# A change to a kernel

A Trainium2 kernel in raw Bass. Each change is traced through the code before it is run; then its result is given, and at the end why.

## The inputs

From the reference program:

~~~python
kernel_name = 'mk_macaron_d1_jaxref_r8_8bfac5'
~~~

The reference program's inputs, by name, type and shape:

~~~text
L0_attn_x: float32 [2, 1024, 128]
L0_attn_W_attn: float32 [128, 384]
L0_attn_b_attn: float32 [384]
L0_attn_W_proj: float32 [128, 128]
L0_attn_b_proj: float32 [128]
L0_attn_score_gain: float32 []
L0_ffn_gate_w: float32 [128, 8]
L0_ffn_gate_bias: float32 [8]
L0_ffn_w_gate: float32 [8, 128, 64]
L0_ffn_w_up: float32 [8, 128, 64]
L0_ffn_w_down: float32 [8, 64, 128]
L0_ffn_sw_gate: float32 [128, 128]
L0_ffn_sw_up: float32 [128, 128]
L0_ffn_sw_down: float32 [128, 128]
~~~

## The kernel

This version passes the check below. Parts that the changes do not touch are left out, as marked.

~~~python
from contextlib import ExitStack
import concourse.bass as bass
from concourse import mybir
F32 = mybir.dt.float32
BF16 = mybir.dt.bfloat16
ALU = mybir.AluOpType
ACT = mybir.ActivationFunctionType
P = 128
B, T, C = 2, 1024, 128
N_HEAD = 16
D = C // N_HEAD
N = B * T
NT = N // P
SPAN = 512
NSPAN = N // SPAN
TPS = SPAN // P
E, I = 8, 64
# ... lines 18 to 20 left out
PARTS = 3
KROWS = PARTS * PARTS * D
G = 4
NQUAD = B * N_HEAD // G
QPB = NQUAD // B
NB = T // P
# ... lines 27 to 33 stand in the diff
    main, extra = ROUNDS[r]
    out = [(main, main * P, main * P)]
# ... lines 36 to 47 left out
class Chain:
    def __init__(self, engine, sem):
        self.engine, self.sem, self.n = engine, sem, 0
    def __call__(self, instruction):
        self.n += 1
        instruction.then_inc(self.sem, 1)
        self.engine.wait_ge(self.sem, self.n)
def build(nc, x_in, w_attn, b_attn, w_proj, b_proj, score_gain, gate_w, gate_bias,
          w_gate, w_up, w_down, sw_gate, sw_up, sw_down, out):
    ctx = ExitStack()
    with ctx:
        def sb(name, shape, dt=F32):
            return ctx.enter_context(nc.sbuf_tensor(name, shape, dt))
        def sem(name):
            return ctx.enter_context(nc.semaphore(name))
        m = type("Memory", (), {})()
        m.X = sb("X", [P, NT, C])
        m.xnT = sb("xnT", [P, N])
# ... lines 66 to 70 left out
        m.gw = sb("gw", [P, 32])
        m.gb = sb("gb", [P, E])
        m.bqk = sb("bqk", [P, 2])
# ... lines 74 to 85 stand in the diff
        m.table = sb("table", [P, 1])
        m.spread = sb("spread", [P, QUARTERS, B, N_HEAD * D])
# ... lines 88 to 91 left out
        m.arena = sb("arena", [P, 29 * 1024])
        m.psum = [ctx.enter_context(nc.psum_tensor(f"bank{i}", [P, 2 * SPAN], F32)) for i in range(4)]
# ... lines 94 to 109 stand in the diff
        self.flat, self.at = m.arena, 0
    def take(self, n, dt=F32):
        words = n if dt == F32 else n // 2
        view = self.flat[:, self.at:self.at + words]
        self.at += words
        assert self.at <= self.flat.shape[1], self.at
        return view if dt == F32 else view.bitcast(dt)
# ... lines 117 to 123 stand in the diff
    with nc.Block() as block:
        @block.sync
        def _(sp):
            for i in range(NSPAN):
                t = slice(i * TPS, (i + 1) * TPS)
                sp.dma_start(m.X[:, t, :], x_v[:, t, :]).then_inc(x_loaded[i], 16)
            sp.dma_start(m.WU[:, 0:E * I].rearrange("h (e i) -> h e i", e=E),
                         w_up.rearrange("e h i -> h e i")).then_inc(m.weights_loaded, 16)
            sp.dma_start(m.WD[:, 0:NCH, :], w_down.rearrange("(c e) i h -> (e i) c h", e=E // NCH))\
# ... lines 133 to 144 stand in the diff
            act.dma_start(m.WA[:, :], w_attn).then_inc(m.weights_loaded, 16)
            act.dma_start(m.WP[:, :], w_proj).then_inc(m.weights_loaded, 16)
            for n in range(2):
                act.dma_start(m.bqk[:, n:n + 1], b_attn[n * C:(n + 1) * C].rearrange("(p a) -> p a", a=1))\
                    .then_inc(m.weights_loaded, 16)
            act.dma_start(m.bv[:, :], row(b_attn[2 * C:3 * C]).to_broadcast([P, C])).then_inc(m.weights_loaded, 16)
            act.dma_start(m.bp[:, :], row(b_proj).to_broadcast([P, C])).then_inc(m.weights_loaded, 16)
            act.dma_start(m.gain[:, :], score_gain.to_broadcast([P, 1])).then_inc(m.weights_loaded, 16)
        @block.gpsimd
        def _(pool):
            nc.gpsimd.memset(m.gw[:, :], 0.0).then_inc(gw_zeroed, 1)
            nc.gpsimd.memset(m.eps[:, :], EPS).then_inc(made, 1)
            nc.gpsimd.memset(m.ident[:, :], 0.0).then_inc(made, 1)
# ... lines 158 to 170 left out
        def _(dve):
            for i in range(NSPAN):
                dve.wait_ge(x_loaded[i], 16)
                span_stats(nc, m, i, stats_ready)
                span_moments(nc, m, dve, i, stats_ready)
def attention_constants(nc, m, sem, pool):
    zeroed, made = sem("operands_zeroed"), sem("attention_constants")
# ... lines 178 to 180 left out
    nc.gpsimd.memset(m.ones_rows[:, :], 0.0).then_inc(made, 1)
# ... lines 182 to 187 stand in the diff
    link(nc.gpsimd.memset(m.ones_rows[:, 2 * D:3 * D], 1.0))
# ... lines 189 to 195 stand in the diff
            d = m.masks[:, r, col:col + P]
            last = nc.gpsimd.affine_select(out=d, in_=d, compare_op=ALU.is_ge, fill=0.0, base=0,
                                           pattern=[[1, P]], channel_multiplier=-1)
    link(last)
def span_stats(nc, m, i, stats_ready):
    for k in range(TPS):
        t = bass.ds(i * TPS + k, 1)
        last = nc.vector.bn_stats(m.stats[:, t, :].rearrange("p a k -> p (a k)"),
                                  m.X[:, t, :].rearrange("p a c -> p (a c)"))
    last.then_inc(stats_ready, 1)
def span_moments(nc, m, dve, i, stats_ready):
    dve.wait_ge(stats_ready, i + 1)
    for t in range(i * TPS, (i + 1) * TPS):
        nc.vector.bn_aggr(m.mv[:, t, :], m.stats[:, t, :])
def layer_norm(nc, m, sem, tag, a, banks):
    s = type("Norm", (), {})()
    s.xn = a.take(NT * C).rearrange("p (n c) -> p n c", n=NT)
    s.std = a.take(NT)
# ... lines 214 to 228 stand in the diff
    act.wait_ge(s.xt_ready, i + 1)
    nc.scalar.activation(m.xnT[:, i * SPAN:(i + 1) * SPAN], s.banks[i % 2], ACT.Copy).then_inc(s.xnT_ready, 1)
def norm_transpose(nc, m, s, pe, i):
    if i >= 2:
# ... lines 233 to 239 stand in the diff
    a = Arena(m)
    b = m.psum
    s = layer_norm(nc, m, sem, tag, a, [b[0][:, 0:SPAN], b[1][:, 0:SPAN]])
    tile8 = lambda k=E: a.take(NT * k).rearrange("p (n e) -> p n e", n=NT)
    score, kept, rank, weight, rest = (tile8() for _ in range(5))
    gsum, grank = (tile8(E // 2) for _ in range(2))
    won = a.take(NT * E * (E - 1)).rearrange("p (n e d) -> p n e d", n=NT, e=E)
    gwon = a.take(NT * (E // 2) * (E // 2 - 1)).rearrange("p (n e d) -> p n e d", n=NT, e=E // 2)
    exT = a.take(SPAN)
    wsum, winv = a.take(NT), a.take(NT)
    parts = a.take(NT * PARTS * E, BF16).rearrange("p (n k e) -> p n k e", n=NT, k=PARTS)
    wT = a.take(N, BF16)
# ... lines 252 to 258 left out
    parts_ready, wt_ready = sem(tag + "_parts_ready"), sem(tag + "_wt_ready")
    wT_zeroed, wT_ready = sem(tag + "_wT_zeroed"), sem(tag + "_wT_ready")
    gate_ready, up_ready, spread_ready = sem(tag + "_gate"), sem(tag + "_up"), sem(tag + "_spread")
# ... lines 262 to 264 left out
    yt_ready, x_added = sem(tag + "_yt"), sem(tag + "_x")
    stats_ready, stored = sem(tag + "_stats"), sem(tag + "_stored")
    gate_ps = [b[0][:, 0:SPAN], b[0][:, SPAN:]]
    up_ps = [b[1][:, 0:SPAN], b[1][:, SPAN:]]
# ... lines 269 to 275 stand in the diff
            def down(i, c, first):
# ... lines 277 to 290 left out
            def products(i, c, again):
                x = m.xnT[:, bass.ds(i * SPAN, SPAN)]
                if again:
                    pe.wait_ge(silu_ready, i * HCH + USED[c])
                nc.tensor.matmul(gate_ps[c % 2], m.WG[:, c * P:(c + 1) * P], x, start=True, stop=True)\
                    .then_inc(gate_ready, 1)
                if again:
                    pe.wait_ge(prod_ready, i * HCH + USED[c])
                nc.tensor.matmul(up_ps[c % 2], m.WU[:, c * P:(c + 1) * P], x, start=True, stop=True)\
                    .then_inc(up_ready, 1)
            def spread(i, c, again):
                if again:
                    pe.wait_ge(hid_ready, i * NCH + (c - 1))
# ... lines 304 to 309 stand in the diff
                    if again:
# ... lines 311 to 316 stand in the diff
                        down(i - 1, NCH, False)
                    if c == 1 and not first:
                        turn_back(i)
            for i in range(NSPAN):
# ... lines 321 to 344 stand in the diff
            turn_back(NSPAN)
        @block.scalar
        def _(act):
# ... lines 348 to 352 left out
            nc.scalar.activation(exT, logit_ps, ACT.Sigmoid).then_inc(exT_ready, 1)
# ... lines 354 to 366 stand in the diff
                    nc.scalar.activation(silu[:, c % 2, :], gate_ps[c % 2], ACT.Silu).then_inc(silu_ready, 1)
                    if c == 0 and not first:
                        take_out(i)
            span(0, True)
            with act.Fori(1, NSPAN) as i:
                span(i, False)
            take_out(NSPAN)
            if out is None:
                nc.scalar.activation(m.table[:, :], m.eps[:, :], ACT.Sqrt)
        if out is not None:
            @block.sync
            def _(sp):
                out_v = out.rearrange("b (n p) c -> p (b n) c", p=P)
                for i in range(NSPAN):
                    t = slice(i * TPS, (i + 1) * TPS)
                    sp.wait_ge(x_added, i + 1)
                    sp.dma_start(out_v[:, t, :], m.X[:, t, :]).then_inc(stored, 16)
# ... lines 384 to 389 stand in the diff
                beside(nc, m, sem, pool)
        @block.vector
# ... lines 392 to 397 stand in the diff
                last = nc.vector.tensor_tensor(score[:, j * TPS:(j + 1) * TPS, :], ex[:, j],
                                               m.gb[:, :].unsqueeze(1).to_broadcast([P, TPS, E]), ALU.add)
            link(last)
            def count_better(v, won, rank, n):
                for d in range(1, n):
                    nc.vector.tensor_tensor(won[:, :, d:n, d - 1], v[:, :, 0:n - d], v[:, :, d:n], ALU.is_ge)
# ... lines 404 to 426 stand in the diff
                nc.vector.tensor_tensor(xs, back_ps, xs, ALU.add).then_inc(x_added, 1)
                if out is None:
                    dve.wait_ge(x_added, n)
                    span_stats(nc, m, n - 1, stats_ready)
            def span(i, first):
                for c in range(HCH):
# ... lines 433 to 435 left out
                    nc.vector.tensor_tensor(h, silu[:, c % 2, :], up_ps[c % 2], ALU.mult).then_inc(prod_ready, 1)
                    if c < NCH:
# ... lines 438 to 443 stand in the diff
            with dve.Fori(1, NSPAN) as i:
# ... lines 445 to 451 left out
def load_quad(nc, m, sp, q_dram, k_dram, q, buf):
    rows = lambda v, lo, hi: v[bass.ds(q * G, G), lo * D:hi * D, :].rearrange("h r t -> r h t")
    for turn in range(PARTS):
        at = turn * PARTS
        sp.dma_start(m.Q[buf][at * D:(at + PARTS) * D, :, :], rows(q_dram, 0, PARTS)).then_inc(m.qk_loaded[buf], 16)
        for lo, hi in ((turn, PARTS), (0, turn)):
            if lo < hi:
                sp.dma_start(m.K[buf][at * D:(at + hi - lo) * D, :, :], rows(k_dram, lo, hi))\
                    .then_inc(m.qk_loaded[buf], 16)
                at += hi - lo
LOAD_DMAS = 3 * PARTS - 1
def project_qkv(nc, m, sem, q_dram, k_dram):
# ... lines 464 to 466 left out
    full, rest = {w: a.take(N) for w in "qk"}, {w: a.take(N) for w in "qk"}
    parts = {w: [a.take(N, BF16) for _ in range(PARTS)] for w in "qk"}
    sign, neg, qbias = a.take(1), a.take(1), a.take(1)
    ksum, kmean = a.take(NSPAN), a.take(B)
# ... lines 471 to 477 stand in the diff
    of = lambda v, b: v[:, b * T:(b + 1) * T]
    with nc.Block() as block:
        @block.tensor
        def _(pe):
            def project(w, b, rows, read):
                n = "qk".index(w)
                for i in range(spb * b, spb * (b + 1)):
                    if b:
                        pe.wait_ge(*read)
                    nc.tensor.matmul(banks[2 * n + i % spb], m.WA[:, n * C:(n + 1) * C],
                                     m.xnT[:, i * SPAN:(i + 1) * SPAN], start=True, stop=True).then_inc(rows, 1)
# ... lines 489 to 544 left out
        def _(dve):
# ... lines 546 to 562 left out
            def v_full(b):
                for i in range(spb * b, spb * (b + 1)):
# ... lines 565 to 567 left out
                    nc.vector.tensor_tensor(m.V[:, b * QPB:(b + 1) * QPB, n0:n0 + TPS, :],
                                            qn(banks[4 + i % spb].rearrange("p (n c) -> p n c", n=TPS)),
                                            qn(m.bv[:, :].unsqueeze(1).to_broadcast([P, TPS, C])),
                                            ALU.add).then_inc(v_out, 1)
# ... lines 572 to 580 left out
            v_full(1)
# ... lines 582 to 600 stand in the diff
    wide_tile = lambda: a.take(G * T).rearrange("p (g t) -> p g t", g=G)
    half_tile = lambda: a.take(G * SPAN).rearrange("p (g t) -> p g t", g=G)
# ... lines 603 to 607 left out
    sums = a.take(T)
    tiles = m.psum[0:3]
    acc = m.psum[3]
    lower_ready, upper_ready = sem("lower_ready"), sem("upper_ready")
    relu_done, square_done = sem("relu_done"), sem("square_done")
    upper_v, upper_a = sem("upper_summed_vector"), sem("upper_summed_scalar")
    fourth_p, fourth_a = sem("fourth_gpsimd"), sem("fourth_scalar")
# ... lines 615 to 621 stand in the diff
    by_v, by_a = upper_by_vector, lambda r, g: not upper_by_vector(r, g)
    sq_p, sq_a = square_by_gpsimd, lambda r, g: not square_by_gpsimd(r, g)
    NV, NA, NP4, NA4 = all_of(by_v), all_of(by_a), all_of(sq_p), all_of(sq_a)
# ... lines 625 to 640 left out
    with nc.Block() as block:
        @block.sync
        def _(sp):
            def store(n):
                sp.wait_ge(sums_out, n)
                for g in range(G):
                    head = att_dram[bass.ds((n - 1) * G + g, 1)].rearrange("h k d t -> (h k d) t")
                    sp.dma_start(head, sums[32 * g:32 * (g + 1), :]).then_inc(sums_stored, 16)
                sp.wait_ge(sums_stored, 16 * G * n)
                sp.sem_inc(sums_free, 1)
            def body(q, buf, nth):
                if not last_quad(q):
                    if not first_quad(q):
                        sp.wait_ge(upper_ready, q * STEPS)
                    load_quad(nc, m, sp, q_dram, k_dram, q + 1, 1 - buf)
# ... lines 656 to 666 stand in the diff
                n = next(i for i, (k, rr, gg) in enumerate(order) if (rr, gg) == (r, g) and k in (kind, "both"))
# ... lines 668 to 672 left out
                at = (rr, gg)
                if k in ("lower", "both"):
                    pe.wait_ge(relu_done, qq * STEPS + steps.index(at) + 1)
                if k in ("upper", "both"):
                    if by_v(*at):
                        pe.wait_ge(upper_v, qq * NV + count(by_v, at))
# ... lines 679 to 690 left out
            def pieces(q, what, r):
                skip = P if what == "relu" else 0
                cut = [(blk, lo, hi, seq - col) for blk, col, seq in tile_blocks(r)
                       for lo, hi in bank_pieces(col + skip, col + width(blk))]
                return [(q, what, r, n == 0, n == len(cut) - 1, *c) for n, c in enumerate(cut)]
# ... lines 696 to 725 left out
            def body(q, buf, nth):
                pe.wait_ge(m.qk_loaded[buf], nth * (16 * LOAD_DMAS))
                for r, g in steps:
                    for kind in ("lower", "upper"):
                        if kind == "lower" or r < NR - 1:
                            wait_tile(q, r, g, kind)
                        fill(q, buf, r, g, kind)
# ... lines 733 to 741 stand in the diff
                for r, g in steps:
                    lo, hi = tile_low(r), T
                    before = {0: -3, 1: -2, 2: 0, 3: 1, 4: -1}[r]
                    if r in (2, 3) or not first_quad(q):
                        dve.wait_ge(relu_summed, q * NR + before + 1)
                        dve.wait_ge(square_done, (q * NR + before) * G + g + 1)
                    dve.wait_ge(lower_ready, q * STEPS + r * G + g + 1)
                    mask = masks[:, 0, 0:SPAN] if r == NR - 1 else masks[:, r, lo:hi]
                    nc.vector.scalar_tensor_tensor(Y(r, g)[:, lo - off(r):hi - off(r)],
                                                   tiles[slot["lower", r, g]][:, lo:hi], 0.0, mask,
                                                   ALU.max, ALU.mult).then_inc(relu_done, 1)
                    if by_v(r, g):
                        dve.wait_ge(upper_ready, q * STEPS + r * G + g + 1)
                        shift = -SPAN if r == NR - 1 else 0
# ... lines 756 to 764 stand in the diff
                act.wait_ge(power_summed, n * NR)
                act.wait_ge(sums_free, n)
                nc.scalar.activation(sums, acc[:, :], ACT.Copy).then_inc(sums_out, 1)
            def body(q, buf, nth):
                for r, g in steps:
# ... lines 770 to 772 left out
                    if by_a(r, g):
                        act.wait_ge(upper_ready, n)
                        shift = -SPAN if r == NR - 1 else 0
# ... lines 776 to 782 stand in the diff
                    z = Z(r, g)[:, lo:hi]
# ... lines 784 to 790 stand in the diff
                        act.wait_ge(square_done, n)
# ... lines 792 to 797 stand in the diff
                src = m.V[:, bass.ds(q, 1), :, :].rearrange("p q n (g d) -> p (q n) g d", g=G)
                nc.gpsimd.tensor_copy(Vq[:, :, :, 0:D], src).then_inc(vq_ready, 1)
            def body(q, buf, nth):
                for r, g in steps:
# ... lines 802 to 804 left out
                    if sq_p(r, g):
                        pool.wait_ge(square_done, q * STEPS + r * G + g + 1)
                        lo = tile_low(r) - off(r)
                        hi = T - off(r)
# ... lines 809 to 891 stand in the diff
def kernel(**inputs):
# ... lines 893 to 907 left out
~~~

## The check

Each version is built for the chip and then run in the instruction-level simulator with its race detector on. The run must end, and the outputs must be finite and agree with the reference within bounds. A version can fail by a data race, a semaphore race, a deadlock, NaN or inf, wrong values, a read of memory that it has not written, or a refusal by the build. The simulator fills memory that was never written with NaN and refuses most reads of bytes that still belong to an earlier tile.

## Change 1, to the kernel above

~~~diff
--- before.py
+++ after.py
@@ -27,7 +27,10 @@
 ROUNDS = [(0, None), (1, 7), (2, 6), (3, 5), (4, None)]
 NR = len(ROUNDS)
 STEPS = NR * G
-QUARTERS = P // (B * N_HEAD)
+HB = B * N_HEAD
+QUARTERS = P // HB
+QT = T // QUARTERS
+HEAD_ROW = [N_HEAD, 0]
 def width(block):
     return T - block * P
 def tile_blocks(r):
@@ -74,12 +77,15 @@
         m.bv = sb("bv", [P, C])
         m.bp = sb("bp", [P, C])
         m.gain = sb("gain", [P, 1])
+        m.ginv = sb("ginv", [P, 1])
         m.ident = sb("ident", [P, P])
         m.identb = sb("identb", [P, P], BF16)
         m.sel = sb("sel", [P, NCH * P], BF16)
         m.ones_rows = sb("ones_rows", [P, 32])
         m.V = sb("V", [P, NQUAD, NB, G * D])
-        m.upper = sb("upper", [P, NB, B * N_HEAD])
+        m.upper = sb("upper", [P, NB, (B + 2) * N_HEAD])
+        m.den = [sb(f"den{i}", [P, QT]) for i in range(B)]
+        m.low = [sb(f"low{i}", [P, QT]) for i in range(B)]
         m.stats = sb("stats", [P, NT, 6])
         m.mv = sb("mv", [P, NT, 2])
         m.eps = sb("eps", [P, 1])
@@ -94,16 +100,15 @@
         q_dram = nc.dram_tensor("q_parts", [B * N_HEAD, PARTS * D, T], BF16, kind="Internal").ap()
         k_dram = nc.dram_tensor("k_parts", [B * N_HEAD, PARTS * D, T], BF16, kind="Internal").ap()
         att_dram = nc.dram_tensor("att", [B * N_HEAD, 4, D, T], F32, kind="Internal").ap()
-        m.num_loaded = sem("num_loaded")
+        m.gate_loaded = sem("gate_loaded")
         m.weights_loaded = sem("weights_loaded")
-        m.parts_stored = [sem("parts_stored0"), sem("parts_stored1")]
+        m.parts_stored = sem("parts_stored")
         m.qk_loaded = [sem("qk_loaded0"), sem("qk_loaded1")]
         load_and_constants(nc, m, sem, x_in, w_attn, b_attn, w_proj, b_proj, score_gain, gate_w,
                            gate_bias, w_gate, w_up, w_down, sw_gate, sw_up, sw_down)
         ffn(nc, m, sem, "f1", attention_constants)
         project_qkv(nc, m, sem, q_dram, k_dram)
         attention(nc, m, sem, q_dram, k_dram, att_dram)
-        merge_heads(nc, m, sem, att_dram)
         ffn(nc, m, sem, "f2", None, out)
 class Arena:
     def __init__(self, m):
@@ -117,7 +122,7 @@
 WEIGHT_DMAS = 13
 def load_and_constants(nc, m, sem, x_in, w_attn, b_attn, w_proj, b_proj, score_gain, gate_w,
                        gate_bias, w_gate, w_up, w_down, sw_gate, sw_up, sw_down):
-    x_loaded, gate_loaded, made = [sem(f"x_loaded{i}") for i in range(NSPAN)], sem("gate_loaded"), sem("constants_made")
+    x_loaded, made = [sem(f"x_loaded{i}") for i in range(NSPAN)], sem("constants_made")
     gw_zeroed, stats_ready = sem("gw_zeroed"), sem("x_stats")
     x_v = x_in.rearrange("b (n p) c -> p (b n) c", p=P)
     row = lambda v: v.rearrange("(a n) -> a n", a=1)
@@ -133,12 +138,13 @@
                 .then_inc(m.weights_loaded, 16)
             sp.dma_start(m.WD[:, NCH, :], sw_down).then_inc(m.weights_loaded, 16)
             sp.dma_start(m.WU[:, E * I:], sw_up).then_inc(m.weights_loaded, 16)
-            sp.wait_ge(gate_loaded, 2 * 16)
         @block.scalar
         def _(act):
             act.wait_ge(gw_zeroed, 1)
-            act.dma_start(m.gw[:, 0:E], gate_w).then_inc(gate_loaded, 16)
-            act.dma_start(m.gb[:, :], row(gate_bias).to_broadcast([P, E])).then_inc(gate_loaded, 16)
+            act.dma_start(m.gw[:, 0:E], gate_w).then_inc(m.gate_loaded, 16)
+            act.dma_start(m.gb[:, :], row(gate_bias).to_broadcast([P, E])).then_inc(m.gate_loaded, 16)
+            act.wait_ge(made, 1)
+            nc.scalar.activation(m.table[:, :], m.eps[:, :], ACT.Sqrt)
             act.dma_start(m.WG[:, 0:E * I].rearrange("h (e i) -> h e i", e=E),
                           w_gate.rearrange("e h i -> h e i")).then_inc(m.weights_loaded, 16)
             act.dma_start(m.WG[:, E * I:], sw_gate).then_inc(m.weights_loaded, 16)
@@ -182,6 +188,10 @@
     nc.gpsimd.memset(m.spread[:, :, :, :], 0.0).then_inc(made, 1)
     nc.gpsimd.memset(m.Vq[:, :, :, :], 0.0).then_inc(made, 1)
     nc.gpsimd.memset(m.masks[:, :, :], 1.0).then_inc(made, 1)
+    nc.gpsimd.memset(m.upper[:, :, :], 0.0)
+    for b in range(B):
+        nc.gpsimd.memset(m.den[b][:, :], 1.0)
+        nc.gpsimd.memset(m.low[b][:, :], 0.0)
     link = Chain(pool, made)
     link.n = 4
     pool.wait_ge(made, 4)
@@ -189,7 +199,8 @@
     link(nc.gpsimd.memset(m.Vq[:, :, :, D:2 * D], 1.0))
     for n in range(QUARTERS):
         last = nc.gpsimd.affine_select(out=m.spread[:, n], in_=m.spread[:, n], compare_op=ALU.not_equal,
-                                       fill=1.0, base=-B * N_HEAD * n, pattern=[[-N_HEAD, B], [-1, N_HEAD], [0, D]],
+                                       fill=1.0, base=-HB * n - HEAD_ROW[0],
+                                       pattern=[[HEAD_ROW[0] - HEAD_ROW[1], B], [-1, N_HEAD], [0, D]],
                                        channel_multiplier=1)
     for r in range(NR - 1):
         for blk, col, seq in tile_blocks(r):
@@ -214,15 +225,22 @@
     s.rstd = a.take(NT)
     s.banks = banks
     s.std_ready, s.rstd_ready = sem(tag + "_std_ready"), sem(tag + "_rstd_ready")
+    s.xn_ready_p = sem(tag + "_xn_ready_gpsimd")
     s.xn_ready, s.xt_ready, s.xnT_ready = sem(tag + "_xn_ready"), sem(tag + "_xt_ready"), sem(tag + "_xnT_ready")
     return s
+def by_gpsimd(t):
+    return t % 2 == 1
+def norm_tiles(op, s, m, tiles, ready):
+    for t in tiles:
+        op(s.xn[:, t, :], m.X[:, t, :], m.mv[:, t, 0:1], s.rstd[:, t:t + 1], ALU.subtract, ALU.mult).then_inc(ready, 1)
 def norm_vector(nc, m, s, dve):
     dve.wait_ge(s.std_ready, 1)
     nc.vector.reciprocal(s.rstd, s.std).then_inc(s.rstd_ready, 1)
     dve.wait_ge(s.rstd_ready, 1)
-    for t in range(NT):
-        nc.vector.tensor_scalar(s.xn[:, t, :], m.X[:, t, :], m.mv[:, t, 0:1], s.rstd[:, t:t + 1],
-                                ALU.subtract, ALU.mult).then_inc(s.xn_ready, 1)
+    norm_tiles(nc.vector.tensor_scalar, s, m, [t for t in range(NT) if not by_gpsimd(t)], s.xn_ready)
+def norm_gpsimd(nc, m, s, pool):
+    pool.wait_ge(s.rstd_ready, 1)
+    norm_tiles(nc.gpsimd.tensor_scalar, s, m, [t for t in range(NT) if by_gpsimd(t)], s.xn_ready_p)
 def norm_root(nc, m, s, act):
     nc.scalar.activation(s.std, m.mv[:, :, 1], ACT.Sqrt, bias=m.eps[:, 0:1]).then_inc(s.std_ready, 1)
 def norm_take(nc, m, s, act, i):
@@ -233,7 +251,8 @@
         pe.wait_ge(s.xnT_ready, i - 1)
     for k in range(TPS):
         t = i * TPS + k
-        pe.wait_ge(s.xn_ready, t + 1)
+        share = len([n for n in range(t + 1) if by_gpsimd(n) == by_gpsimd(t)])
+        pe.wait_ge(s.xn_ready_p if by_gpsimd(t) else s.xn_ready, share)
         last = nc.tensor.transpose(s.banks[i % 2][:, k * P:(k + 1) * P], s.xn[:, t, :], m.ident[:, :])
     last.then_inc(s.xt_ready, 1)
 def ffn(nc, m, sem, tag, beside=None, out=None):
@@ -269,7 +288,7 @@
     spread_ps = [b[2][:, 0:SPAN], b[2][:, SPAN:]]
     down_ps, back_ps = b[3][:, 0:SPAN], b[3][:, SPAN:]
     logit_ps, ex_ps = b[2][:, 0:SPAN], b[2][:, SPAN:]
-    wt_ps = b[3][:, :].bitcast(BF16)
+    wt_ps = back_ps.bitcast(BF16)
     with nc.Block() as block:
         @block.tensor
         def _(pe):
@@ -304,6 +323,11 @@
                 nc.tensor.matmul(spread_ps[c % 2], m.sel[:, c * P:(c + 1) * P],
                                  wT[:, bass.ds(i * SPAN, SPAN)], start=True, stop=True)\
                     .then_inc(spread_ready, 1)
+            def turn_weights(j):
+                for k in range(TPS):
+                    last = nc.tensor.transpose(wt_ps[32 * j:32 * j + PARTS * E, k * P:(k + 1) * P],
+                                               parts[:, j * TPS + k, :, :].rearrange("p k e -> p (k e)"), m.identb[:, :])
+                last.then_inc(wt_ready, 1)
             def span(i, first):
                 for c in range(HCH):
                     again = not first or c >= 2
@@ -311,6 +335,10 @@
                         products(i, c, True)
                     if c < NCH:
                         spread(i, c, again)
+                    if first and c == 3:
+                        pe.wait_ge(parts_ready, 2)
+                        for j in range(1, NSPAN):
+                            turn_weights(j)
                     if c >= 1:
                         down(i, c - 1, first)
                     elif not first:
@@ -321,24 +349,24 @@
                 norm_transpose(nc, m, s, pe, i)
             for i in range(NSPAN):
                 pe.wait_ge(s.xnT_ready, i + 1)
+                if tag == "f1" and i == 0:
+                    pe.wait_ge(m.gate_loaded, 16 * 2)
                 last = nc.tensor.matmul(logit_ps[32 * i:32 * (i + 1), :], m.gw[:, :],
                                         m.xnT[:, i * SPAN:(i + 1) * SPAN], start=True, stop=True)
             last.then_inc(logits_ready, 1)
             if tag == "f1":
                 pe.wait_ge(m.weights_loaded, 16 * WEIGHT_DMAS)
-            products(0, 0, False)
             pe.wait_ge(exT_ready, 1)
             for k in range(TPS):
                 last = nc.tensor.transpose(ex_ps[:, k * P:(k + 1) * P], exT[:, k * P:(k + 1) * P], m.ident[:, :])
             last.then_inc(ex_ready, 1)
+            products(0, 0, False)
             products(0, 1, False)
             pe.wait_ge(parts_ready, 1)
-            for t in range(NT):
-                last = nc.tensor.transpose(wt_ps[0:PARTS * E, t * P:(t + 1) * P],
-                                           parts[:, t, :, :].rearrange("p k e -> p (k e)"), m.identb[:, :])
-            last.then_inc(wt_ready, 1)
+            turn_weights(0)
             pe.wait_ge(wT_ready, 1)
             span(0, True)
+            pe.wait_ge(wT_ready, NSPAN)
             with pe.Fori(1, NSPAN) as i:
                 span(i, False)
             down(NSPAN - 1, NCH, False)
@@ -354,13 +382,18 @@
             def take_out(n):
                 act.wait_ge(down_done, n)
                 nc.scalar.activation(yT, down_ps, ACT.Copy, scale=0.5).then_inc(y_ready, 1)
+            def take_weights(j):
+                act.wait_ge(wt_ready, j + 1)
+                nc.scalar.activation(wT[0:PARTS * E, j * SPAN:(j + 1) * SPAN], wt_ps[32 * j:32 * j + PARTS * E, 0:SPAN],
+                                     ACT.Copy).then_inc(wT_ready, 1)
             def span(i, first):
                 for c in range(HCH):
                     if first and c == 2:
                         act.wait_ge(wT_zeroed, 1)
-                        act.wait_ge(wt_ready, 1)
-                        nc.scalar.activation(wT[0:PARTS * E, :], wt_ps[0:PARTS * E, :], ACT.Copy)\
-                            .then_inc(wT_ready, 1)
+                        take_weights(0)
+                    if first and c == 4:
+                        for j in range(1, NSPAN):
+                            take_weights(j)
                     act.wait_ge(gate_ready, i * HCH + c + 1)
                     if not first or c >= 2:
                         act.wait_ge(prod_ready, i * HCH + USED[c])
@@ -384,6 +417,7 @@
                 sp.wait_ge(stored, 16 * NSPAN)
         @block.gpsimd
         def _(pool):
+            norm_gpsimd(nc, m, s, pool)
             nc.gpsimd.memset(wT.bitcast(F32), 0.0).then_inc(wT_zeroed, 1)
             if beside is not None:
                 pool.wait_ge(wT_zeroed, 1)
@@ -392,6 +426,8 @@
         def _(dve):
             link = Chain(dve, link_sem)
             norm_vector(nc, m, s, dve)
+            if tag == "f1":
+                dve.wait_ge(m.gate_loaded, 16 * 2)
             dve.wait_ge(ex_ready, 1)
             ex = ex_ps.rearrange("p (k j e) -> p j k e", j=NSPAN, k=TPS)[:, :, :, 0:E]
             for j in range(NSPAN):
@@ -404,23 +440,31 @@
                     last = nc.vector.tensor_tensor(won[:, :, 0:d, d - 1], v[:, :, n - d:n], v[:, :, 0:d], ALU.is_gt)
                 link(last)
                 link(nc.vector.tensor_reduce(rank, won, mybir.AxisListType.X, ALU.add))
-            link(nc.vector.tensor_tensor(gsum, score[:, :, 0:E:2], score[:, :, 1:E:2], ALU.add))
-            count_better(gsum, gwon, grank, E // 2)
-            for k in range(2):
-                last = nc.vector.scalar_tensor_tensor(kept[:, :, k:E:2], grank, 2.0, score[:, :, k:E:2],
-                                                      ALU.is_lt, ALU.mult)
-            link(last)
-            count_better(kept, won, rank, E)
-            link(nc.vector.scalar_tensor_tensor(weight, rank, 2.0, score, ALU.is_lt, ALU.mult))
-            link(nc.vector.tensor_reduce(wsum, weight, mybir.AxisListType.X, ALU.add))
-            link(nc.vector.tensor_scalar(wsum, wsum, 1e-20, None, ALU.add))
-            link(nc.vector.reciprocal(winv, wsum))
-            link(nc.vector.scalar_tensor_tensor(weight, weight, 2.5, winv.unsqueeze(2).to_broadcast([P, NT, E]),
-                                                ALU.mult, ALU.mult))
-            link(nc.vector.tensor_copy(parts[:, :, 0, :], weight))
-            link(nc.vector.tensor_tensor(rest, weight, parts[:, :, 0, :], ALU.subtract))
-            link(nc.vector.tensor_copy(parts[:, :, 1, :], rest))
-            nc.vector.tensor_tensor(parts[:, :, 2, :], rest, parts[:, :, 1, :], ALU.subtract).then_inc(parts_ready, 1)
+            def pick_groups(t):
+                link(nc.vector.tensor_tensor(gsum[:, t], score[:, t, 0:E:2], score[:, t, 1:E:2], ALU.add))
+                count_better(gsum[:, t], gwon[:, t], grank[:, t], E // 2)
+                for k in range(2):
+                    last = nc.vector.scalar_tensor_tensor(kept[:, t, k:E:2], grank[:, t], 2.0, score[:, t, k:E:2],
+                                                          ALU.is_lt, ALU.mult)
+                link(last)
+            def pick_experts(t):
+                count_better(kept[:, t], won[:, t], rank[:, t], E)
+                link(nc.vector.scalar_tensor_tensor(weight[:, t], rank[:, t], 2.0, score[:, t], ALU.is_lt, ALU.mult))
+            def weigh(t):
+                link(nc.vector.tensor_reduce(wsum[:, t], weight[:, t], mybir.AxisListType.X, ALU.add))
+                link(nc.vector.tensor_scalar(wsum[:, t], wsum[:, t], 1e-20, None, ALU.add))
+                link(nc.vector.reciprocal(winv[:, t], wsum[:, t]))
+                inv = winv[:, t].unsqueeze(2).to_broadcast([P, t.stop - t.start, E])
+                link(nc.vector.scalar_tensor_tensor(weight[:, t], weight[:, t], 2.5, inv, ALU.mult, ALU.mult))
+                link(nc.vector.tensor_copy(parts[:, t, 0, :], weight[:, t]))
+                link(nc.vector.tensor_tensor(rest[:, t], weight[:, t], parts[:, t, 0, :], ALU.subtract))
+                link(nc.vector.tensor_copy(parts[:, t, 1, :], rest[:, t]))
+                nc.vector.tensor_tensor(parts[:, t, 2, :], rest[:, t], parts[:, t, 1, :], ALU.subtract)\
+                    .then_inc(parts_ready, 1)
+            now, later = slice(0, TPS), slice(TPS, NT)
+            pick_groups(now)
+            pick_experts(now)
+            weigh(now)
             def add_to_x(n):
                 dve.wait_ge(yt_ready, n)
                 xs = m.X[:, bass.ds((n - 1) * TPS, TPS), :].rearrange("p n c -> p (n c)")
@@ -438,6 +482,12 @@
                         dve.wait_ge(prod_ready, i * HCH + c + 1)
                         dve.wait_ge(spread_ready, i * NCH + c + 1)
                         nc.vector.tensor_tensor(h, h, spread_ps[c % 2], ALU.mult).then_inc(hid_ready, 1)
+                    if first and c == 0:
+                        pick_groups(later)
+                    if first and c == 1:
+                        pick_experts(later)
+                    if first and c == 2:
+                        weigh(later)
                     if c == 2 and not first:
                         add_to_x(i)
             span(0, True)
@@ -471,7 +521,7 @@
     spb = NSPAN // B
     chain, sign_ready, k_done = sem("qkv_chain"), sem("sign_ready"), sem("k_with_bias")
     q_rows, k_rows, v_rows = sem("q_rows"), sem("k_rows"), sem("v_rows")
-    v_out = sem("v_out")
+    v_out, quad0_stored = sem("v_out"), sem("quad0_stored")
     full_ready = {w: sem(w + "_full") for w in "qk"}
     high, middle, rest_ready = ({w: sem(f"{w}_{n}") for w in "qk"} for n in ("high", "middle", "rest"))
     low = {w: sem(w + "_low") for w in "qk"}
@@ -582,19 +632,26 @@
             low_part(e, "k", 1)
         @block.gpsimd
         def _(pool):
+            norm_gpsimd(nc, m, s, pool)
+            pool.wait_ge(s.xn_ready, NT // 2)
+            pool.wait_ge(s.xn_ready_p, NT // 2)
+            nc.gpsimd.tensor_tensor(m.X[:, :, :], m.X[:, :, :], m.bp[:, :].unsqueeze(1).to_broadcast([P, NT, C]),
+                                    ALU.add)
             rest_part((pool.wait_ge, nc.gpsimd.tensor_tensor), "q", 1)
             low_part((pool.wait_ge, nc.gpsimd.tensor_tensor), "q", 1)
         @block.sync
         def _(sp):
-            for b in range(B):
+            def store_parts(b, h0, h1, done):
                 for n, ready in enumerate((high, middle, low)):
                     for w, dram in (("q", q_dram), ("k", k_dram)):
                         sp.wait_ge(ready[w], b + 1)
-                        rows = dram[b * N_HEAD:(b + 1) * N_HEAD, n * D:(n + 1) * D, :]
-                        sp.dma_start(rows, of(parts[w][n], b)).then_inc(m.parts_stored[b], 16)
-                if b == 0:
-                    sp.wait_ge(m.parts_stored[0], 16 * 2 * PARTS)
-                    load_quad(nc, m, sp, q_dram, k_dram, 0, 0)
+                        rows = dram[b * N_HEAD + h0:b * N_HEAD + h1, n * D:(n + 1) * D, :]
+                        sp.dma_start(rows, of(parts[w][n], b)[h0 * D:h1 * D, :]).then_inc(done, 16)
+            store_parts(0, 0, G, quad0_stored)
+            sp.wait_ge(quad0_stored, 16 * 2 * PARTS)
+            load_quad(nc, m, sp, q_dram, k_dram, 0, 0)
+            store_parts(0, G, N_HEAD, m.parts_stored)
+            store_parts(1, 0, N_HEAD, m.parts_stored)
 def attention(nc, m, sem, q_dram, k_dram, att_dram):
     a = Arena(m)
     Q, K, masks, Vq = m.Q, m.K, m.masks, m.Vq
@@ -615,7 +672,8 @@
     sums_out, sums_stored = sem("sums_out"), sem("sums_stored")
     power_summed, relu_summed = sem("power_round_summed"), sem("relu_round_summed")
     sums_free = sem("sums_free")
-    vq_ready, num_loaded = sem("vq_ready"), m.num_loaded
+    vq_ready = sem("vq_ready")
+    merge = Merge(nc, m, sem)
     steps = [(r, g) for r in range(NR) for g in range(G)]
     count = lambda who, upto, inclusive=True: sum(who(r, g) for r, g in steps[:steps.index(upto) + inclusive])
     all_of = lambda who: sum(who(r, g) for r, g in steps)
@@ -656,11 +714,11 @@
                 if not first_quad(q):
                     store(q)
             sp.sem_inc(sums_free, 1)
-            sp.wait_ge(m.parts_stored[1], 16 * 2 * PARTS)
+            sp.wait_ge(m.parts_stored, 16 * 4 * PARTS)
             quads(sp, body)
-            sp.dma_start(m.xnT[:, 0:T], att_dram[0:N_HEAD, 0, :, :]).then_inc(num_loaded, 16)
-            sp.dma_start(m.xnT[0:P - G * D, T:], att_dram[N_HEAD:B * N_HEAD - G, 0, :, :]).then_inc(num_loaded, 16)
-            store(NQUAD)
+            merge.load(sp, att_dram)
+            sp.wait_ge(sums_out, NQUAD)
+            merge.load_last_quad(sp, sums)
         @block.tensor
         def _(pe):
             def wait_tile(q, r, g, kind):
@@ -733,9 +791,16 @@
                     for piece in plan(q, r)[g]:
                         add_piece(*piece)
             quads(pe, body)
-            for what, r in (("relu", 3), ("power", 3), ("relu", 4), ("power", 4)):
+            for what, r in (("relu", 3), ("power", 3), ("relu", 4)):
                 for piece in pieces(NQUAD - 1, what, r):
                     add_piece(*piece)
+            pe.wait_ge(relu_done, NQUAD * STEPS)
+            pe.wait_ge(upper_v, NQUAD * NV)
+            pe.wait_ge(upper_a, NQUAD * NA)
+            merge.turn_upper(pe)
+            for piece in pieces(NQUAD - 1, "power", 4):
+                add_piece(*piece)
+            merge.tensor(pe, sums_out, NQUAD)
         @block.vector
         def _(dve):
             def body(q, buf, nth):
@@ -756,9 +821,10 @@
                         for blk, col, seq in tile_blocks(r):
                             src = tiles[slot["upper", r, g]][:, col + shift:col + width(blk) + shift]
                             last = nc.vector.tensor_scalar(src, src, 0.0, 0.0, ALU.max, ALU.add,
-                                                           accum_out=m.upper[:, blk, bass.ds(q * G + g, 1)])
+                                                           accum_out=m.upper[:, blk, bass.ds(q * G + g + N_HEAD, 1)])
                         last.then_inc(upper_v, 1)
             quads(dve, body)
+            merge.vector(dve)
         @block.scalar
         def _(act):
             def evacuate(n):
@@ -776,7 +842,7 @@
                         for blk, col, seq in tile_blocks(r):
                             src = tiles[slot["upper", r, g]][:, col + shift:col + width(blk) + shift]
                             last = nc.scalar.activation(src, src, ACT.Relu,
-                                                        accum_out=m.upper[:, blk, bass.ds(q * G + g, 1)])
+                                                        accum_out=m.upper[:, blk, bass.ds(q * G + g + N_HEAD, 1)])
                         last.then_inc(upper_a, 1)
                     lo = tile_low(r) - off(r)
                     hi = T - off(r)
@@ -784,7 +850,7 @@
                     if not first_quad(q):
                         act.wait_ge(power_summed, (q - 1) * NR + r + 1)
                     elif (r, g) == (0, 0):
-                        act.wait_ge(m.parts_stored[1], 16 * 2 * PARTS)
+                        act.wait_ge(m.parts_stored, 16 * 4 * PARTS)
                     act.wait_ge(relu_done, n)
                     nc.scalar.activation(z, Y(r, g)[:, lo:hi], ACT.Square).then_inc(square_done, 1)
                     if sq_a(r, g):
@@ -792,6 +858,7 @@
                         nc.scalar.activation(z, z, ACT.Square).then_inc(fourth_a, 1)
             quads(act, body)
             evacuate(NQUAD)
+            nc.scalar.activation(m.table[:, :], m.eps[:, :], ACT.Sqrt)
         @block.gpsimd
         def _(pool):
             def copy_v(q):
@@ -809,83 +876,106 @@
                         z = Z(r, g)[:, lo:hi]
                         nc.gpsimd.tensor_tensor(z, z, z, ALU.mult).then_inc(fourth_p, 1)
             copy_v(0)
-            nc.gpsimd.tensor_tensor(m.X[:, :, :], m.X[:, :, :], m.bp[:, :].unsqueeze(1).to_broadcast([P, NT, C]),
-                                    ALU.add)
             quads(pool, body)
-def merge_heads(nc, m, sem, att_dram):
-    a = Arena(m)
-    HEADS = B * N_HEAD
-    QT = T // QUARTERS
-    num = m.xnT
-    den, low, mad, rden = a.take(QT), a.take(QT), a.take(QT), a.take(QT)
-    att = a.take(N)
-    ginv = a.take(1)
-    loaded, chain = sem("merge_loaded"), sem("merge_chain")
-    upper_t, rden_ready, spread_ready = sem("upper_t"), sem("rden_ready"), sem("rden_spread")
-    att_ready, proj_ready = sem("att_ready"), sem("proj_ready")
-    x_added, stats_ready = sem("attention_added"), sem("attention_stats")
-    upper_ps = m.psum[0][:, 0:QT]
-    spread_ps = m.psum[1:3]
-    proj_ps = [m.psum[3][:, 0:SPAN], m.psum[3][:, SPAN:], m.psum[0][:, 0:SPAN], m.psum[0][:, SPAN:]]
-    with nc.Block() as block:
-        @block.sync
-        def _(sp):
+class Merge:
+    def __init__(self, nc, m, sem):
+        self.nc, self.m = nc, m
+        self.num = m.xnT
+        self.num_loaded = [sem("num_loaded0"), sem("num_loaded1")]
+        self.dmas = [2 * QUARTERS + 1, 4 * QUARTERS + 1 + G]
+        self.upper_t, self.rden_ready, self.spread_ready = sem("upper_t"), sem("rden_ready"), sem("rden_spread")
+        self.chain, self.att_ready, self.proj_ready = sem("merge_chain"), sem("att_ready"), sem("proj_ready")
+        self.x_added, self.stats_ready = sem("attention_added"), sem("attention_stats")
+        self.upper_ps = [m.psum[0][:, b * QT:(b + 1) * QT] for b in range(B)]
+        self.spread_ps = [m.psum[1], m.psum[3]]
+        self.proj_ps = [m.psum[2][:, 0:SPAN], m.psum[2][:, SPAN:], m.psum[0][:, SPAN:], m.psum[1][:, 0:SPAN]]
+    def load(self, sp, att_dram):
+        m = self.m
+        for b in range(B):
+            heads = N_HEAD if b < B - 1 else N_HEAD - G
+            v = att_dram[b * N_HEAD:b * N_HEAD + heads]
+            for k, dst in ((2, m.low[b]), (1, m.den[b])):
+                for n in range(QUARTERS):
+                    row = n * HB + HEAD_ROW[b]
+                    sp.dma_start(dst[row:row + heads, :], v[:, k, 0, n * QT:(n + 1) * QT])\
+                        .then_inc(self.num_loaded[b], 16)
+            sp.dma_start(self.num[0:heads * D, b * T:(b + 1) * T], v[:, 0, :, :]).then_inc(self.num_loaded[b], 16)
+    def load_last_quad(self, sp, sums):
+        m = self.m
+        b, first = B - 1, N_HEAD - G
+        for k, dst in ((2, m.low[b]), (1, m.den[b])):
             for n in range(QUARTERS):
-                for k, dst in ((2, low), (1, den)):
-                    sp.dma_start(dst[n * HEADS:(n + 1) * HEADS, :], att_dram[:, k, 0, n * QT:(n + 1) * QT])\
-                        .then_inc(loaded, 16)
-            sp.dma_start(num[P - G * D:, T:], att_dram[HEADS - G:, 0, :, :]).then_inc(m.num_loaded, 16)
-        @block.tensor
-        def _(pe):
-            per = NB // QUARTERS
+                row = n * HB + HEAD_ROW[b] + first
+                sp.dma_start(dst[row:row + G, :], sums[k * D:P:32, n * QT:(n + 1) * QT])\
+                    .then_inc(self.num_loaded[b], 16)
+        for g in range(G):
+            at = (first + g) * D
+            sp.dma_start(self.num[at:at + D, b * T:], sums[32 * g:32 * g + D, :]).then_inc(self.num_loaded[b], 16)
+    def turn_upper(self, pe):
+        nc, m = self.nc, self.m
+        per = NB // QUARTERS
+        for b in range(B):
             for i in range(NB):
                 n, k = i // per, i % per
-                last = nc.tensor.matmul(upper_ps[n * HEADS:(n + 1) * HEADS, k * P:(k + 1) * P], m.upper[:, i, :],
-                                        m.ident[:, :], start=True, stop=True)
-            last.then_inc(upper_t, 1)
-            pe.wait_ge(rden_ready, 1)
-            for b in range(B):
-                for n in range(QUARTERS):
-                    last = nc.tensor.matmul(spread_ps[b][:, n * QT:(n + 1) * QT], m.spread[:, n, b, :], rden,
-                                            start=True, stop=True)
-                    if n % (QUARTERS // 2) == QUARTERS // 2 - 1:
-                        last.then_inc(spread_ready, 1)
-            for i in range(NSPAN):
-                pe.wait_ge(att_ready, i + 1)
+                last = nc.tensor.matmul(self.upper_ps[b][n * HB:(n + 1) * HB, k * P:(k + 1) * P],
+                                        m.upper[:, i, b * HB:(b + 1) * HB], m.ident[:, :], start=True, stop=True)
+        last.then_inc(self.upper_t, 1)
+    def tensor(self, pe, sums_out, last_sums):
+        nc, m = self.nc, self.m
+        for b in range(B):
+            pe.wait_ge(self.rden_ready, b + 1)
+            if b == B - 1:
+                pe.wait_ge(sums_out, last_sums)
+            for n in range(QUARTERS):
+                last = nc.tensor.matmul(self.spread_ps[b][:, n * QT:(n + 1) * QT], m.spread[:, n, b, :], m.den[b][:, :],
+                                        start=True, stop=True)
+                if n % 2 == 1:
+                    last.then_inc(self.spread_ready, 1)
+            for i in range(b * NSPAN // B, (b + 1) * NSPAN // B):
+                pe.wait_ge(self.att_ready, i + 1)
                 for k in range(TPS):
                     t = i * TPS + k
-                    last = nc.tensor.matmul(proj_ps[i][:, k * P:(k + 1) * P], att[:, t * P:(t + 1) * P],
+                    last = nc.tensor.matmul(self.proj_ps[i][:, k * P:(k + 1) * P], self.num[:, t * P:(t + 1) * P],
                                             m.WP[:, :], start=True, stop=True)
-                last.then_inc(proj_ready, 1)
-        @block.scalar
-        def _(act):
-            nc.scalar.activation(m.table[:, :], m.eps[:, :], ACT.Sqrt)
-        @block.vector
-        def _(dve):
-            link = Chain(dve, chain)
-            link(nc.vector.reciprocal(ginv, m.gain[:, :]))
-            dve.wait_ge(upper_t, 1)
-            dve.wait_ge(loaded, 16 * 2 * QUARTERS)
-            link(nc.vector.tensor_tensor(mad, upper_ps, low, ALU.add))
+                last.then_inc(self.proj_ready, 1)
+    def vector(self, dve):
+        nc, m = self.nc, self.m
+        link = Chain(dve, self.chain)
+        def invert(b):
+            mad = m.low[b][:, :]
+            dve.wait_ge(self.num_loaded[b], 16 * self.dmas[b])
+            link(nc.vector.tensor_tensor(mad, self.upper_ps[b], mad, ALU.add))
             link(nc.vector.tensor_scalar(mad, mad, 2.0 / T, 1e-6, ALU.mult, ALU.add))
-            link(nc.vector.tensor_scalar(mad, mad, ginv[:, 0:1], None, ALU.mult))
+            link(nc.vector.tensor_scalar(mad, mad, m.ginv[:, 0:1], None, ALU.mult))
             link(nc.vector.tensor_tensor(mad, mad, mad, ALU.mult))
             link(nc.vector.tensor_tensor(mad, mad, mad, ALU.mult))
-            link(nc.vector.scalar_tensor_tensor(rden, mad, 1e-6, den, ALU.mult, ALU.add))
-            nc.vector.reciprocal(rden, rden).then_inc(rden_ready, 1)
-            dve.wait_ge(m.num_loaded, 16 * 3)
-            for i in range(NSPAN):
-                dve.wait_ge(spread_ready, i + 1)
-                sl = slice(i * SPAN, (i + 1) * SPAN)
-                rd = spread_ps[i // 2][:, (i % 2) * SPAN:(i % 2 + 1) * SPAN]
-                nc.vector.tensor_tensor(att[:, sl], num[:, sl], rd, ALU.mult).then_inc(att_ready, 1)
-            for i in range(NSPAN):
-                dve.wait_ge(proj_ready, i + 1)
-                xs = m.X[:, i * TPS:(i + 1) * TPS, :].rearrange("p n c -> p (n c)")
-                nc.vector.tensor_tensor(xs, proj_ps[i], xs, ALU.add).then_inc(x_added, 1)
-                dve.wait_ge(x_added, i + 1)
-                span_stats(nc, m, i, stats_ready)
-                span_moments(nc, m, dve, i, stats_ready)
+            den = m.den[b][:, :]
+            link(nc.vector.scalar_tensor_tensor(den, mad, 1e-6, den, ALU.mult, ALU.add))
+            nc.vector.reciprocal(den, den).then_inc(self.rden_ready, 1)
+        def divide(i):
+            dve.wait_ge(self.spread_ready, i + 1)
+            sl = slice(i * SPAN, (i + 1) * SPAN)
+            rd = self.spread_ps[i // 2][:, (i % 2) * SPAN:(i % 2 + 1) * SPAN]
+            nc.vector.tensor_tensor(self.num[:, sl], self.num[:, sl], rd, ALU.mult).then_inc(self.att_ready, 1)
+        def add_to_x(i):
+            dve.wait_ge(self.proj_ready, i + 1)
+            xs = m.X[:, i * TPS:(i + 1) * TPS, :].rearrange("p n c -> p (n c)")
+            nc.vector.tensor_tensor(xs, self.proj_ps[i], xs, ALU.add).then_inc(self.x_added, 1)
+            dve.wait_ge(self.x_added, i + 1)
+            span_stats(nc, m, i, self.stats_ready)
+            span_moments(nc, m, dve, i, self.stats_ready)
+        link(nc.vector.reciprocal(m.ginv[:, :], m.gain[:, :]))
+        dve.wait_ge(self.upper_t, 1)
+        invert(0)
+        divide(0)
+        divide(1)
+        add_to_x(0)
+        invert(1)
+        add_to_x(1)
+        divide(2)
+        divide(3)
+        add_to_x(2)
+        add_to_x(3)
 _INS = ['L0_attn_x', 'L0_attn_W_attn', 'L0_attn_b_attn', 'L0_attn_W_proj', 'L0_attn_b_proj', 'L0_attn_score_gain',
         'L0_ffn_gate_w', 'L0_ffn_gate_bias', 'L0_ffn_w_gate', 'L0_ffn_w_up', 'L0_ffn_w_down', 'L0_ffn_sw_gate',
         'L0_ffn_sw_up', 'L0_ffn_sw_down']
~~~

### Trace

1. The diff, in order.
 - Constants: `HB`=32, `QUARTERS`=4, `QT`=256, `HEAD_ROW`=[16, 0].
 - Memory: adds `ginv`, `den`/`low` per batch; `upper` grows from 32 to 64 columns.
 - Semaphores: `gate_loaded` is shared, `parts_stored` becomes one; `merge_heads` goes.
 - Load block: SP's gate wait goes, an early Sqrt comes.
 - Constants: memsets of `upper`, `den`, `low`; `spread` gets a new base and pattern.
 - Norm: odd tiles go to GpSimd with `xn_ready_p`.
 - ffn: `wt_ps` shrinks to the `back_ps` bank, one 32-partition quadrant per span; routing is split into `now` and `later`; `products(0, 0)` moves.
 - qkv: `X += bp` moves here; stores split off quad 0.
 - Attention: `upper` columns shift by 16, and `Merge` runs inside the block.

2. Gate operands. Is anything read before it lands? SP's `wait_ge(gate_loaded, 32)` protected `gw` and `gb`. PE now waits `m.gate_loaded, 16 * 2` before its first logit matmul, and DVE waits the same before adding `m.gb`. Both DMAs must finish for 32. `WEIGHT_DMAS` recount: SP 4, ACT 2 for `WG` and 7 others, 13 in all. The early Sqrt reads `m.eps` after `made`>=1, whose first increment is the eps memset.

3. Norm split. Even t waits `xn_ready` >= t/2+1, odd t waits `xn_ready_p` >= (t+1)/2: t=0→1, t=1→1, t=7→4, t=15→8. Each engine makes 8 increments. GpSimd waits `rstd_ready` and touches only SBUF. Can DVE's `add_to_x` overwrite X under the GpSimd norm? PE transposes all 16 tiles before the logits, and DVE's work follows `ex_ready`, so the chain orders it.

4. Routing weights. `wt_ps[32*j:32*j+24, k*128:...]` covers bf16 columns 0..511, 1024 bytes of one bank, starting at partitions 0, 32, 64, 96. `down_ps` is the other bank of `b[3]`, so the transposes' clearing of written bits leaves the open down sum alone. `turn_weights(1..3)` writes quadrants 1..3 while ACT may read an earlier one; the Trainium skill's PSUM page says different quadrants of one bank may be accessed together. ACT waits `wt_ready` >= j+1, so never on the quadrant being written. The first `turn_back` comes after `pe.wait_ge(wT_ready, NSPAN)`.

5. Does span 0 deadlock? DVE: c=0 hid, `pick_groups(later)`; c=1 hid, `pick_experts`; c=2 needs gate/up 2 and spread 2, then `weigh(later)` makes `parts_ready`=2. PE at c=3 has issued product 3 and spread 3 (hid>=2) before waiting for 2. ACT takes 1..3 at c=4, after silu 3. PE's c=4 products need only earlier silu and prod values. No cycle. Spread 0 and 1 overwrite `logit_ps` and `ex_ps`: the first was read before `exT_ready`, the second before `parts_ready`=1, since `score` is formed for all j first. Span 0 reads only `wT` columns 0..511, made by `take_weights(0)`, with the other rows zeroed. `now` and `later` slices are disjoint, and dependent DVE steps go through `link`.

6. qkv. `X += bp` waits for 8 DVE and 8 GpSimd norm tiles; `bp` landed before f1 ended, by PE's weights wait. Stores: quad 0 sends 6 DMAs, waited as 96, then is loaded; 6 rest DMAs for b=0 and 6 for b=1 give 192 = `16 * 4 * PARTS`. Both SP, before loading quad 1, and ACT, before its first Z write, wait for 192.

7. Does a Y write by DVE now meet b=0 stores still in flight? In words, the qkv arena is xn, std, rstd 2080, full 4096, rest 4096, so the parts start at 10272. The Y/Z allocation is left out. Tiles come in multiples of 2048 words and each parts array is 1024 words with both batch halves, so a tile reaching into the b=0 halves also reaches b=1 halves, in flight before the change too. Two wide tiles and a half end at 10240. The printed lines show no new conflict, though the layout itself is not visible.

8. Row mapping. `upper` is written at q*4+g+16: batch 0 in 16..31, batch 1 in 32..47. `turn_upper` takes 0..31, then 32..63, so heads stand in rows 16..31 and 0..15, as `HEAD_ROW` says. `spread` is one where p = 32n+16-16b+h: b=0→32n+16+h, b=1→32n+h. Unused rows have upper 0, low 0, den 1, hence a finite reciprocal under zero weights. The memsets write those rows before the attention block.

9. Last quad. Earlier quads: `store(7)` waits 16*4*7 before `merge.load`. `sums` row 32g+8k+d: `sums[8:128:32]` is rows 8, 40, 72, 104 for den and 16, 48, 80, 112 for low, four rows into 32n+12. Heads 12..15 of `num` go to 96..127. Dropping `store(NQUAD)` leaves `sums_free` at 1+7=8, what `evacuate(8)` needs. DMAs: b=0 has 8+1=9; b=1 has 9+8+4=21, matching `dmas`. Is the step of 32 legal? It stands in dim 0, from which the DMA takes its partition; no later dim steps partitions.

10. PSUM in `Merge`. `turn_upper` writes `psum[0]` bank 0 after `relu_done` 160 and full `upper_v`/`upper_a`, so all three tiles have been read and `upper` is written. The open sum in `psum[3]` is another bank. Spread 0 goes to `psum[1]`; spread 1 to `psum[3]` after `sums_out` 8. Projections 0 and 1 use `psum[2]`, 2 uses `psum[0]` upper bank, 3 uses `psum[1]` lower bank after `att_ready` 4, past the `divide(0)` read.

11. Order in `Merge`. DVE: invert 0, divide 0, 1, add 0, invert 1, add 1, divide 2, 3, add 2, 3. PE: rden 1, spread_ready 2, att 1, att 2, then rden 2, spread_ready 4, att 3, att 4. `add_to_x(0)` needs proj 1, which needs only att 1. `invert(1)` needs ACT's evacuation, which depends on PE pieces already issued. `num_loaded[b]` is waited before `num` is multiplied. It ends.

12. Space grows by about 5 KiB per partition; declarations are left out, so no total can be formed.

13. No fault was found. The riskiest new accesses are the partition-strided `sums` DMA, ordered by `sp.wait_ge(sums_out, NQUAD)`, and the quadrant sharing of the `wt_ps` bank, closed by `act.wait_ge(wt_ready, j + 1)`. Unseen space and arena lines are the remaining risk. The forecast is a pass.

Verdict before the run: it passes the check (chance of passing: 80 in 100).

### Result

The version passed the check.

## Why change 1 passed

A near version failed with a data race:

~~~text
PsumBankConflict: PSUM bank conflict (core 0): Activation READ(bank3) and the earlier PE WRITE(bank3) both use PSUM bank 7, partitions 0-31, and nothing orders them: the earlier instruction is PE instruction #50 and engine Activation is only synchronized with PE instructions through #46.
Prior Instruction I-250 :  PE Matmult out=[dt.bfloat16@bank3_set+1408:[[2048, 24], [1, 128]]] in=[dt.bfloat16@identb_set:[[128, 128], [1, 128]], dt.bfloat16@arena_set+9224:[[59392, 128], [1, 24]]] start_tensor_calc=True stop_tensor_calc=True is_transpose=True tile_size=(128, 32) tile_position=(0, 0)  update:S[f1_wt_ready]++1
[cut]
~~~

From that version to this one:

~~~diff
--- before.py
+++ after.py
@@ -325,9 +325,6 @@
                     .then_inc(spread_ready, 1)
             def turn_weights(j):
-                if j == 3:
-                    pe.wait_ge(wT_ready, 2)
                 for k in range(TPS):
-                    at = (j % 2) * SPAN + k * P
-                    last = nc.tensor.transpose(wt_ps[0:PARTS * E, at:at + P],
+                    last = nc.tensor.transpose(wt_ps[32 * j:32 * j + PARTS * E, k * P:(k + 1) * P],
                                                parts[:, j * TPS + k, :, :].rearrange("p k e -> p (k e)"), m.identb[:, :])
                 last.then_inc(wt_ready, 1)
@@ -341,8 +338,6 @@
                     if first and c == 3:
                         pe.wait_ge(parts_ready, 2)
-                        turn_weights(1)
-                        turn_weights(2)
-                    if first and c == 4:
-                        turn_weights(3)
+                        for j in range(1, NSPAN):
+                            turn_weights(j)
                     if c >= 1:
                         down(i, c - 1, first)
@@ -390,6 +385,5 @@
             def take_weights(j):
                 act.wait_ge(wt_ready, j + 1)
-                at = (j % 2) * SPAN
-                nc.scalar.activation(wT[0:PARTS * E, j * SPAN:(j + 1) * SPAN], wt_ps[0:PARTS * E, at:at + SPAN],
+                nc.scalar.activation(wT[0:PARTS * E, j * SPAN:(j + 1) * SPAN], wt_ps[32 * j:32 * j + PARTS * E, 0:SPAN],
                                      ACT.Copy).then_inc(wT_ready, 1)
             def span(i, first):
@@ -399,6 +393,6 @@
                         take_weights(0)
                     if first and c == 4:
-                        take_weights(1)
-                        take_weights(2)
+                        for j in range(1, NSPAN):
+                            take_weights(j)
                     act.wait_ge(gate_ready, i * HCH + c + 1)
                     if not first or c >= 2:
@@ -408,5 +402,4 @@
                         take_out(i)
             span(0, True)
-            take_weights(3)
             with act.Fori(1, NSPAN) as i:
                 span(i, False)
~~~

The weight transposes were the easiest place to break. PE writes spans 1 to 3 back to back, `for j in range(1, NSPAN): turn_weights(j)`, while ACT may already be reading an earlier one, and all sit in one PSUM bank. What keeps them apart is the partition start `wt_ps[32 * j:32 * j + PARTS * E, k * P:(k + 1) * P]`: each span has its own 32-partition quadrant. `act.wait_ge(wt_ready, j + 1)` orders the read of quadrant j after its own writes, and `pe.wait_ge(wT_ready, NSPAN)` comes before `back_ps` is reused.

The near version put every span on partitions 0-23 and changed only the columns by `(j % 2) * SPAN`. In its message, `arena_set+9224` less the parts base 8960 (4480 words) is 264 = 11 × 24, so tile 11, the last transpose of `turn_weights(2)`; `bank3_set+1408` is 1024 + 384, which agrees. ACT was synchronized only through #46, four instructions earlier, the end of `turn_weights(1)`. The reader is therefore `take_weights(1)`, at other columns of the same quadrant.

The deciding rule is in the message and in the Trainium skill's PSUM page: two engines must be ordered per bank and quadrant, whatever the columns. The pass is a simulator result; a chip was not run.

The trace in hindsight. The forecast was right. Step 4 decided it: the use of four quadrants of one bank is what separates this version from the failing one; the wait `act.wait_ge(wt_ready, j + 1)` stands in both. The recounts hold: 13 weight DMAs, 192 for the stores, 9 and 21 loads, 160 for `relu_done`, 5124 bytes of growth. Step 7 rested on arena lines left out and step 12 on declarations left out. The pass settles the space, and in the simulator the step-32 partition read of `sums` and the Y/Z overlap with stores in flight.

To carry over. When one engine fills pieces of a PSUM bank while another drains earlier pieces, check that each unordered write and read pair differs in bank or in 32-partition quadrant; separate columns are not enough.
